# A change to a kernel

A Trainium2 kernel in Tile. Each change is traced through the code before it is run; then its result is given, and at the end why.

## The inputs

From the reference program:

~~~python
kernel_name = 'mk_seq_preln_d1_jaxref_r8_71c02e'
~~~

The reference program's inputs, by name, type and shape:

~~~text
L0_attn_x: float32 [2, 1024, 256]
L0_attn_q_kernel: float32 [256, 256]
L0_attn_k_kernel: float32 [256, 64]
L0_attn_v_kernel: float32 [256, 64]
L0_attn_out_kernel: float32 [256, 256]
L0_ffn_gate_w: float32 [60, 256]
L0_ffn_shared_gate_w: float32 [1, 256]
L0_ffn_w13: float32 [60, 352, 256]
L0_ffn_w2: float32 [60, 256, 176]
L0_ffn_se_gate_up_w: float32 [1408, 256]
L0_ffn_se_down_w: float32 [256, 704]
~~~

## The kernel

This version passes the check below. Parts that the changes do not touch are left out, as marked.

~~~python
from contextlib import ExitStack
import concourse.bass as bass
import concourse.tile as tile
from concourse import mybir
from concourse.masks import make_identity
from concourse._compat import with_exitstack
F32 = mybir.dt.float32
BF16 = mybir.dt.bfloat16
I32 = mybir.dt.int32
AF = mybir.ActivationFunctionType
ALU = mybir.AluOpType
AX = mybir.AxisListType
PSUM = bass.MemoryType.PSUM
P = 128
B, T, C = 2, 1024, 256
NT = B * T // P
TPB = T // P
NH, NKV, H = 16, 4, 16
G = NH // NKV
CC = C // P
QB = 512
NQ = T // QB
E, I = 60, 176
ISH = 704
NC2 = -(-ISH // P)
TOPK = 4
IB = I - P
W1C = 2 * P + 64 + IB
LN_EPS = 1e-5
RMS_EPS = 1e-6
FB = 512
RB = 4
CAP = 208
SP = CAP // 2
OB = -(-(NT * P - CAP) // P)
EC = E * CAP
SLT, TOK = C, C + TOPK
XR = C + 16
WARM = 14
NEWTON = 3
NONE = 1e6
@with_exitstack
def attention_moe_kernel(
    ctx: ExitStack,
    tc: tile.TileContext,
# ... lines 46 to 56 left out
):
# ... lines 58 to 60 left out
    def pool(name, bufs, side="left", space=None):
        kw = {"side": side} if space is None else {"space": space}
        s = ExitStack()
        return s.enter_context(tc.tile_pool(name=name, bufs=bufs, reuse_waits="tile", **kw)), s
    const = ctx.enter_context(tc.tile_pool(name="const", bufs=1, side="left"))
    small = ctx.enter_context(tc.tile_pool(name="small", bufs=4, side="left"))
    wpool = ctx.enter_context(tc.tile_pool(name="wpool", bufs=4, side="left"))
    acc = const.tile([P, NT, C], F32, name="acc")
    ident = const.tile([P, P], F32, name="ident")
    wgate_sb = const.tile([P, CC, E + 1], F32, name="wgate_sb")
    dram = ctx.enter_context(tc.tile_pool(name="dram", bufs=1, space=bass.MemoryType.DRAM))
    xg = dram.tile([EC + E * OB * P, XR], F32, name="xg")
    yt = dram.tile([TOPK * NT * P, C], F32, name="yt")
    def row_stats(src, mv, i):
        st = small.tile([P, nc.vector.BN_STATS_DIM], F32, tag="st", name=f"st{i}")
        nc.vector.bn_stats(st, src)
        nc.vector.bn_aggr(mv, st)
    def rsqrt_of(dst, var, eps, n):
        rows = eps if isinstance(eps, tuple) else (eps,)
        dims = [P, n] if len(rows) == 1 else [P, len(rows), n]
        v = small.tile(dims, F32, tag=f"rs_v{len(rows)}", name="rs_v")
        y = small.tile(dims, F32, tag=f"rs_y{len(rows)}", name="rs_y")
        t = small.tile(dims, F32, tag=f"rs_t{len(rows)}", name="rs_t")
        if len(rows) == 1:
            nc.vector.tensor_scalar_add(v, var, eps)
        else:
            for k, f in enumerate(rows):
                nc.vector.tensor_scalar_add(v[:, k, :], var[:, k, :], f)
        nc.vector.tensor_scalar(
            y.bitcast(I32), v.bitcast(I32), -0.5, 1597463007.0, ALU.mult, ALU.add
        )
        for k in range(NEWTON):
            nc.vector.tensor_mul(t, y, y)
            nc.vector.scalar_tensor_tensor(t, t, -0.5, v, ALU.mult, ALU.mult)
            nc.vector.scalar_tensor_tensor(
                dst if k == NEWTON - 1 else y, t, 1.5, y, ALU.add, ALU.mult
            )
# ... lines 98 to 102 left out
    pj, pj_s = pool("pj", 2, "right")
    wqkv_sb = pj.tile([P, CC, NH * H + 2 * NKV * H], F32, name="wqkv_sb", bufs=1)
    nc.scalar.dma_start(wqkv_sb, wqkv.rearrange("(c p) n -> p c n", p=P))
    rope_sb = pj.tile([P, TPB, 2 * H], F32, name="rope_sb", bufs=1)
    nc.scalar.dma_start(rope_sb, rope)
    odd_sb = const.tile([P, 1], I32, name="odd_sb")
    nc.sync.dma_start(odd_sb, odd)
    wout_sb = ends_of.tile([P, G // 2, C], F32, name="wout_sb")
    nc.sync.dma_start(wout_sb, wout)
    nc.sync.dma_start(wgate_sb, wgate.rearrange("(c p) n -> p c n", p=P))
    tri_sb = const.tile([P, P], F32, name="tri_sb")
    nc.sync.dma_start(tri_sb, tri)
    qpad = [pj.tile([P, G, NKV, 32], F32, name=f"qpad{i}", bufs=1) for i in range(2)]
    kpad = [pj.tile([P, RB, NKV, 32], F32, name=f"kpad{i}", bufs=1) for i in range(2)]
    vaug = att.tile([P, NT, NKV, 3 * H], F32, name="vaug")
# ... lines 118 to 121 left out
    void = pj.tile([SP, 2, XR], F32, name="void", bufs=1)
# ... lines 123 to 127 left out
    zero = pj.tile([P, 2, C], F32, name="zero", bufs=1)
# ... lines 129 to 132 left out
    base = const.tile([P, E], F32, name="base")
    base2 = const.tile([P, E], F32, name="base2")
    base3 = const.tile([P, E], F32, name="base3")
    slotid = const.tile([SP, 2 * E], F32, name="slotid")
    rowno = const.tile([P, OB], F32, name="rowno")
    kplace = const.tile([P, TOPK], F32, name="kplace")
    tokno = const.tile([P, NT], F32, name="tokno")
    for t, pattern, first, by_row in (
        (base, [[CAP, E]], 1, 0),
        (base2, [[OB * P - CAP, E]], EC - CAP, 0),
        (base3, [[OB * P, E]], 1 + EC - CAP, 0),
        (slotid, [[CAP, E], [SP, 2]], 1, 1),
        (rowno, [[P, OB]], CAP, 1),
# ... lines 146 to 155 left out
    tri_b = const.tile([P, P], BF16, name="tri_b")
    nc.gpsimd.tensor_copy(tri_b, tri_sb)
    ones_b = const.tile([P, P], BF16, name="ones_b")
    nc.gpsimd.memset(ones_b, 1.0)
    pad = const.tile([P, RB, 8 - TOPK], F32, name="pad")
    for f in range(8 - TOPK):
        nc.gpsimd.memset(pad[:, :, f : f + 1], -1.0 - f)
    took = const.tile([P, NT, E], BF16, name="took")
    before = const.tile([P, NT + 1, E], BF16, name="before")
    nc.gpsimd.memset(before[:, 0, :], 0.0)
    mv2 = const.tile([P, NT, 2], F32, name="mv2")
    rstd2 = const.tile([P, NT], F32, name="rstd2")
    sg = const.tile([P, NT], F32, name="sg")
    wk = const.tile([P, NT, TOPK], F32, name="wk")
    idx = const.tile([P, NT, TOPK], I32, name="idx")
    cnt = const.tile([P, E], F32, name="cnt")
    nblk = const.tile([1, E + 1], I32, name="nblk")
    mv = const.tile([P, NT, 2], F32, name="mv")
    rstd = const.tile([P, NT], F32, name="rstd")
    ss = const.tile([P, 2, NT], F32, name="ss")
    rqk = const.tile([P, 2, NT], F32, name="rqk")
    qk0, qk0_s = pool("qk0", 1, "left")
    qT = [(qk0, att)[b].tile([P, G, T], F32, name=f"qT{b}") for b in range(B)]
    kT = [(qk0, att)[b].tile([P, T], F32, name=f"kT{b}") for b in range(B)]
# ... lines 180 to 182 left out
    def bank(n, name):
        return ps_misc.tile([P, n], F32, tag="misc", name=name)
    def any_bank(n, name):
        return ps_sc.tile([P, 2 * QB], F32, tag="sc", name=name)[:, 0:n]
    def project(tiles, bank, first):
        copy = nc.scalar.copy if first else nc.vector.tensor_copy
        of = slice(tiles[0], tiles[-1] + 1)
        set_ = tiles[0] // RB
        b, c0 = tiles[0] // TPB, tiles[0] % TPB * P
        hh = H // 2
        for k, i in enumerate(tiles):
            row_stats(acc[:, i, :], mv[:, i, :], i)
            if k % 2 and not first:
                yield
        rsqrt_of(rstd[:, of], mv[:, of, 1], LN_EPS, RB)
        xn, xnT, u, t2 = {}, {}, {}, {}
        for k, i in enumerate(tiles):
            xn[i] = pj.tile([P, C], F32, tag="xn", bufs=RB, name=f"xn{i}")
            nc.vector.tensor_scalar(
                xn[i], acc[:, i, :], mv[:, i, 0:1], rstd[:, i : i + 1], ALU.subtract, ALU.mult
            )
            if k % 2:
                yield
        for k in range(0, RB, 2):
            tp = bank(2 * CC * P, f"xtp{tiles[k]}").rearrange("p (t c n) -> p t c n", t=2, c=CC)
            for t in range(2):
                for c in range(CC):
                    nc.tensor.transpose(
                        tp[:, t, c, :], xn[tiles[k + t]][:, c * P : (c + 1) * P], ident
                    )
            both = pj.tile([P, 2, CC, P], F32, tag="xnT", name=f"xnT{tiles[k]}")
            copy(both, tp)
            for t in range(2):
                xnT[tiles[k + t]] = both[:, t]
            yield
        for k, i in enumerate(tiles):
            cs = rope_sb[:, i % TPB, :]
            pq = bank(384, f"pq{i}")
            for c in range(CC):
                nc.tensor.matmul(
                    pq, lhsT=xnT[i][:, c, :], rhs=wqkv_sb[:, c, :], start=c == 0, stop=c == CC - 1
                )
            u[i] = pj.tile([P, G + 1, NKV, H], F32, tag="u", bufs=2 * RB, name=f"u{i}")
            nc.vector.tensor_copy(u[i].rearrange("p j g h -> p (j g h)"), pq[:, 0:320])
            nc.vector.tensor_copy(
                vaug[:, i].rearrange("p g (w h) -> p g w h", w=3)[:, :, 0:3:2, :],
                pq[:, 320:384]
                .rearrange("p (g w h) -> p g w h", g=NKV, w=1)
                .to_broadcast([P, NKV, 2, H]),
            )
            for s, (part, f) in enumerate(((u[i][:, 0:G], 1.0 / (NH * H)), (u[i][:, G], 0.25))):
                sq = pj.tile([P, G, NKV, H], F32, tag="sq", bufs=1, name=f"sq{i}_{s}")
                sq = sq if s == 0 else sq[:, 0]
                if first:
                    nc.scalar.activation(
                        sq, part, AF.Square, scale=f**0.5, accum_out=ss[:, s, i : i + 1]
                    )
                else:
                    nc.vector.scalar_tensor_tensor(
                        sq, part, f, part, ALU.mult, ALU.mult, accum_out=ss[:, s, i : i + 1]
                    )
            t2[i] = pj.tile([P, G, NKV, H], F32, tag="t2", bufs=2 * RB, name=f"t2_{i}")
            for to, fr, s0 in ((0, hh, H), (hh, 0, H + hh)):
                nc.gpsimd.tensor_tensor(
                    t2[i][:, :, :, to : to + hh].rearrange("p j g h -> p (j g) h"),
                    u[i][:, 0:G, :, fr : fr + hh].rearrange("p j g h -> p (j g) h"),
                    cs[:, None, s0 : s0 + hh].to_broadcast([P, NH, hh]),
                    ALU.mult,
                )
            k1 = pj.tile([P, NKV, H], F32, tag="k1", name=f"k1_{i}")
            k2 = pj.tile([P, NKV, H], F32, tag="k2", name=f"k2_{i}")
            nc.vector.tensor_tensor(
                k1, u[i][:, G], cs[:, None, 0:H].to_broadcast([P, NKV, H]), ALU.mult
            )
            for to, fr, s0 in ((0, hh, H), (hh, 0, H + hh)):
                nc.vector.tensor_tensor(
                    k2[:, :, to : to + hh],
                    u[i][:, G, :, fr : fr + hh],
                    cs[:, None, s0 : s0 + hh].to_broadcast([P, NKV, hh]),
                    ALU.mult,
                )
            nc.vector.tensor_add(kpad[set_ % 2][:, k, :, 0:H], k1, k2)
            yield
        tp = bank(RB * P, f"ktp{set_}").rearrange("p (t n) -> p t n", t=RB)
        for k in range(RB):
            nc.tensor.transpose(
                tp[:, k, :], kpad[set_ % 2][:, k].rearrange("p g h -> p (g h)"), ident
            )
        copy(kT[b][:, c0 : c0 + RB * P], tp.rearrange("p t n -> p (t n)"))
        rsqrt_of(rqk[:, :, of], ss[:, :, of], (RMS_EPS, H * RMS_EPS), RB)
        yield
        def queries(i):
            cs = rope_sb[:, i % TPB, :]
            q1 = pj.tile([P, G, NKV, H], F32, tag="q1", name=f"q1_{i}")
            rq = rqk[:, 0, i : i + 1]
            nc.vector.scalar_tensor_tensor(
                q1.rearrange("p j g h -> p (j g) h"),
                u[i][:, 0:G].rearrange("p j g h -> p (j g) h"),
                rq,
                cs[:, None, 0:H].to_broadcast([P, NH, H]),
                ALU.mult,
                ALU.mult,
            )
            nc.vector.scalar_tensor_tensor(
                qpad[i % 2][:, :, :, 0:H].rearrange("p j g h -> p (j g) h"),
                t2[i].rearrange("p j g h -> p (j g) h"),
                rq,
                q1.rearrange("p j g h -> p (j g) h"),
                ALU.mult,
                ALU.add,
            )
        queries(tiles[0])
        yield
        for k, i in enumerate(tiles):
            tp = bank(G * P, f"qtp{i}").rearrange("p (j n) -> p j n", j=G)
            for j in range(G):
                nc.tensor.transpose(
                    tp[:, j, :], qpad[i % 2][:, j].rearrange("p g h -> p (g h)"), ident
                )
            copy(qT[b][:, :, c0 + k * P : c0 + (k + 1) * P], tp)
            if k + 1 < RB:
                queries(tiles[k + 1])
                yield
    def scores(b, qb, jp, jj, s):
        t0, s0, j = qb * QB, s * P, 2 * jp + jj
        scs = []
        for half in range(2):
            sc = ps_sc.tile([P, 2, QB], F32, tag="sc", name="sc")
            scs.append(sc)
            for gg in range(2):
                r = 32 * (2 * half + gg)
                nc.tensor.matmul(
                    sc[:, gg, :],
                    lhsT=kT[b][r : r + 32, s0 : s0 + P],
                    rhs=qT[b][r : r + 32, j, t0 : t0 + QB],
                    start=True,
                    stop=True,
                )
        es = []
        i = b * TPB + s
        for sc in scs:
            ex = att.tile([P, 2, QB], F32, tag="ex", bufs=4, name="ex")
            nc.scalar.activation(ex, sc, AF.Exp, scale=rqk[:, 1, i : i + 1])
            es.append(ex)
        return es
    SWAP = [(m + H) % 32 for m in range(32)]
    slow = []
    num = den = None
    def group_end(av, encT, jp, jj):
        nonlocal num, den
        if jj == 0:
            num = ends_of.tile([P, QB], F32, tag="num", bufs=2, name="num")
            den = ends_of.tile([P, QB], F32, tag="den", bufs=2, name="den")
            nc.vector.tensor_copy(num, av)
            slow.append(lambda d=den, n=num: nc.vector.stream_shuffle(d, n, SWAP))
            return
        while slow:
            slow.pop(0)()
        n, d = num, den
        den2 = ends_of.tile([P, QB], F32, tag="den2", bufs=1, name="den2")
        nc.vector.copy_predicated(n, odd_sb.to_broadcast([P, QB]), av)
        nc.vector.stream_shuffle(den2, av, SWAP)
        slow.append(lambda: nc.vector.copy_predicated(d, odd_sb.to_broadcast([P, QB]), den2))
        for c in range(0, QB, P):
            slow.append(lambda c=c: nc.vector.reciprocal(d[:, c : c + P], d[:, c : c + P]))
        slow.append(lambda: nc.vector.tensor_mul(encT[:, jp, :], n, d))
    def out_step(i, t, encT):
        def step():
            po = bank(2 * C, f"po{i}").rearrange("p (t c) -> p t c", t=2)
            for k in range(2):
                for jp in range(G // 2):
                    nc.tensor.matmul(
                        po[:, k, :],
                        lhsT=encT[:, jp, (t + k) * P : (t + k + 1) * P],
                        rhs=wout_sb[:, jp, :],
                        start=jp == 0,
                        stop=jp == G // 2 - 1,
                    )
            nc.vector.tensor_add(acc[:, i : i + 2, :], po, acc[:, i : i + 2, :])
        return step
    scatters = []
    def route(n, tiles, gap, copy):
        nt = len(tiles)
        of_n = slice(tiles[0], tiles[-1] + 1)
        def rtile(tag, width):
            return rw.tile([P, RB, width], F32, tag=tag, name=f"{tag}{n}")[:, 0:nt, :]
        for i in tiles:
            row_stats(acc[:, i, :], mv2[:, i, :], i)
        rsqrt_of(rstd2[:, of_n], mv2[:, of_n, 1], LN_EPS, nt)
        for i in tiles:
            nc.vector.tensor_scalar(
                xs[:, i, 0:C],
                acc[:, i, :],
                mv2[:, i, 0:1],
                rstd2[:, i : i + 1],
                ALU.subtract,
                ALU.mult,
            )
        nc.gpsimd.tensor_copy(xs[:, of_n, TOK], tokno[:, of_n])
        yield
        lg = rtile("lg", E + 1)
        for t, i in enumerate(tiles):
            yield
            tp = bank(CC * P, f"tp2_{i}").rearrange("p (c n) -> p c n", c=CC)
            for c in range(CC):
                nc.tensor.transpose(tp[:, c, :], xs[:, i, c * P : (c + 1) * P], ident)
            cols = slice(i * P, (i + 1) * P)
            copy(x2T[:, :, cols], tp)
            yield
            lp = bank(E + 1, f"lg{i}")
            for c in range(CC):
                nc.tensor.matmul(
                    lp,
                    lhsT=x2T[:, c, cols],
                    rhs=wgate_sb[:, c, :],
                    start=c == 0,
                    stop=c == CC - 1,
                )
            nc.vector.tensor_copy(lg[:, t, :], lp)
        nmx = small.tile([P, RB], F32, tag="nmx", name=f"nmx{n}")[:, 0:nt]
        nc.vector.tensor_reduce(nmx, lg[:, :, 0:E], AX.X, ALU.max)
        ex = rtile("rex", E)
        nc.vector.tensor_tensor(
            ex, lg[:, :, 0:E], nmx[:, :, None].to_broadcast([P, nt, E]), ALU.subtract
        )
        nc.scalar.activation(ex, ex, AF.Exp)
        nc.scalar.activation(sg[:, of_n], lg[:, :, E], AF.Exp, scale=-1.0)
        nc.vector.tensor_scalar_add(sg[:, of_n], sg[:, of_n], 1.0)
        nc.vector.reciprocal(sg[:, of_n], sg[:, of_n])
        sm = small.tile([P, RB], F32, tag="sm", name=f"sm{n}")[:, 0:nt]
        nc.vector.tensor_reduce(sm, ex, AX.X, ALU.add)
        nc.vector.reciprocal(sm, sm)
        pr = rtile("pr", E + 4)
        nc.vector.tensor_mul(pr[:, :, 0:E], ex, sm[:, :, None].to_broadcast([P, nt, E]))
        nc.gpsimd.tensor_copy(pr[:, :, E : E + 4], pad[:, 0:nt, :])
        top = rtile("top", 8)
        for t in range(nt):
            nc.vector.max(top[:, t, :], pr[:, t, 0:E])
        nc.vector.tensor_copy(top[:, :, TOPK:8], pad[:, 0:nt, :])
        rest = rtile("rest", E + 4)
        for t in range(nt):
            nc.vector.match_replace(rest[:, t, :], top[:, t, :], pr[:, t, :], 0.0)
        cw = rtile("cw", E)
# ... lines 426 to 428 left out
        nc.vector.tensor_copy(took[:, of_n, :], mk)
        for i in tiles:
            nc.gpsimd.tensor_add(before[:, i + 1, :], before[:, i, :], took[:, i, :])
        for _ in range(gap):
            yield
        yield
        pos = bank(nt * 64, f"pos{n}").rearrange("p (t e) -> p t e", t=nt)
        for t, i in enumerate(tiles):
            nc.tensor.matmul(
                pos[:, t, 0:E], lhsT=tri_b, rhs=took[:, i, :], start=True, stop=False
            )
            nc.tensor.matmul(
                pos[:, t, 0:E], lhsT=ones_b, rhs=before[:, i, :], start=False, stop=True
            )
        slot = rtile("slot", E)
        nc.vector.tensor_tensor(
            slot, pos[:, :, 0:E], base[:, None, :].to_broadcast([P, nt, E]), ALU.add
        )
        more = rtile("more", E)
        nc.vector.scalar_tensor_tensor(
            more,
            pos[:, :, 0:E],
            CAP - 0.5,
            base2[:, None, :].to_broadcast([P, nt, E]),
            ALU.is_gt,
            ALU.mult,
        )
        nc.vector.tensor_add(slot, slot, more)
        nc.vector.tensor_mul(slot, slot, mk)
        at = rtile("at", 8)
        for t, i in enumerate(tiles):
            nc.vector.max(at[:, t, :], slot[:, t, :])
        a4 = at[:, :, 0:TOPK]
        none = rtile("none", TOPK)
        nc.vector.tensor_scalar(none, a4, 0.0, NONE, ALU.is_equal, ALU.mult)
        nc.vector.scalar_tensor_tensor(idx[:, of_n, :], a4, -1.0, none, ALU.add, ALU.add)
        nc.vector.tensor_copy(xs[:, of_n, SLT : SLT + TOPK], a4)
        for i in tiles:
            for k in range(TOPK):
                s = nc.gpsimd.indirect_dma_start(
                    out=xg[:, :],
                    out_offset=bass.IndirectOffsetOnAxis(ap=idx[:, i, k : k + 1], axis=0),
                    in_=xs[:, i, :],
                    in_offset=None,
                    bounds_check=EC + E * OB * P - 1,
                    oob_is_err=False,
                )
                if scatters:
                    tc.declare_no_dep(s.ins, group="scatter", reason="rows of their own")
                tc.add_to_no_dep_group("scatter", s.ins)
                scatters.append(s)
        hit = rw.tile([P, E], F32, tag="hit", name=f"hit{n}")
        for t, i in enumerate(tiles):
            for k in range(TOPK):
                nc.vector.scalar_tensor_tensor(
                    hit,
                    slot[:, t, :],
                    at[:, t, k : k + 1],
                    cw[:, t, :],
                    ALU.is_equal,
                    ALU.mult,
                    accum_out=wk[:, i, k : k + 1],
                )
    def count():
        tot = bank(E, "tot")
        nc.tensor.matmul(tot, lhsT=ones_b, rhs=before[:, NT, :], start=True, stop=True)
        nc.vector.tensor_copy(cnt, tot)
        more = rw.tile([1, E, OB], F32, name="more_b", bufs=1)
        nc.vector.tensor_tensor(
            more,
            cnt[0:1, :, None].to_broadcast([1, E, OB]),
            rowno[0:1, None, :].to_broadcast([1, E, OB]),
            ALU.is_gt,
        )
        over = rw.tile([1, E + 1], F32, name="over", bufs=1)
        nc.vector.tensor_reduce(over[:, 0:E], more, AX.X, ALU.add)
        nc.vector.tensor_reduce(over[:, E : E + 1], over[:, 0:E], AX.X, ALU.max)
        nc.vector.tensor_copy(nblk, over)
    added = []
    def shared(blocks, sw, ps_sg, ps_so):
        def ups(n, hs):
            for m in range(NC2):
                last = m == NC2 - 1
                ps = []
                for part in range(1 if last else 2):
                    p = ps_sg.tile([P, FB], F32, tag=f"sg{part}", name=f"sg{n}_{m}_{part}")
                    c0 = (2 * m + part) * P
                    for c in range(CC):
                        nc.tensor.matmul(
                            p,
                            lhsT=ws1_sb[:, c, c0 : c0 + P],
                            rhs=x2T[:, c, n * FB : (n + 1) * FB],
                            start=c == 0,
                            stop=c == CC - 1,
# ... lines 523 to 532 left out
        def downs(n, hs):
            for t in range(FB // P):
                i = n * (FB // P) + t
                po = ps_so.tile([P, C], F32, tag="so", name=f"so{i}")
# ... lines 537 to 550 left out
        ahead = None
        for n in blocks:
            hs = sw.tile([P, NC2, FB], F32, tag="hs", name=f"hs{n}")
# ... lines 554 to 559 left out
    def up(xT, w, h, n, ps_gu, name):
        ab = ps_gu.tile([P, 2, P * 2], F32, tag="gua", name=f"gua{name}")
        ps = {"ga": ab[:, 0, :], "ua": ab[:, 1, :]}
        ps["gub"] = ps_gu.tile([P, P * 2], F32, tag="gub", name=f"gub{name}")
        for part, c0, m in (("ga", 0, P), ("ua", P, P), ("gub", 2 * P, 64 + IB)):
# ... lines 565 to 576 left out
    scattered = []
    def send_back(y, at):
        s = nc.gpsimd.indirect_dma_start(
            out=yt[:, :],
            out_offset=bass.IndirectOffsetOnAxis(ap=at, axis=0),
            in_=y,
            in_offset=None,
            bounds_check=TOPK * NT * P - 1,
            oob_is_err=False,
        )
        if scattered:
            tc.declare_no_dep(s.ins, group="back", reason="rows of their own")
        tc.add_to_no_dep_group("back", s.ins)
        scattered.append(s)
    def place(dst, rows, me):
        n = rows.shape[0]
        k0 = small.tile([n, 1], F32, tag="k0", name="k0")
        hit = small.tile([n, TOPK], F32, tag="wh", name="wh")
        nc.vector.scalar_tensor_tensor(
            hit, rows[:, SLT : SLT + TOPK], me, kplace[0:n, :], ALU.is_equal, ALU.mult,
            accum_out=k0,
        )
        nc.vector.tensor_add(dst, k0, rows[:, TOK : TOK + 1])
    order = [
        (b, qb, jp, jj, s)
        for b in range(B)
        for qb in range(NQ)
        for jp in range(G // 2)
        for jj in range(2)
        for s in range(TPB)
    ]
    with tc.manual_schedule(engines={mybir.EngineType.PE}), ExitStack() as both:
        both.enter_context(
            tc.manual_schedule(engines={mybir.EngineType.Activation, mybir.EngineType.DVE})
        )
        warm = any_bank(P, "warm")
        for _ in range(WARM):
            nc.tensor.matmul(warm, lhsT=ident, rhs=ident, start=True, stop=True)
        for _ in project(range(RB), any_bank, True):
            pass
        late = project(range(RB, TPB), bank, False)
        R = len(order)
        RQ = R // (B * NQ)
        behind = [(0, late)]
        for k in (2, 3):
            behind.append((0, project(range(k * RB, (k + 1) * RB), bank, False)))
        ends = []
        def fill(r):
            if ends and ends[0][0] <= r:
                ends.pop(0)[1]()
                return
            while behind and behind[0][0] <= r:
                try:
                    next(behind[0][1])
                    return
                except StopIteration:
                    behind.pop(0)
        encT = av = None
        for _ in range(5):
            next(late)
        ahead = scores(*order[0])
        for r, (b, qb, jp, jj, s) in enumerate(order):
            if r == R // B:
                for _, steps in behind:
                    assert next(steps, R) == R
                behind.clear()
                pj_s.close()
                qk0_s.close()
                fc, fc_s = pool("fc", 1, "left")
                xs = fc.tile([P, NT, XR], F32, name="xs")
                nc.gpsimd.memset(xs[:, :, C:XR], 0.0)
                x2T = fc.tile([P, CC, NT * P], F32, name="x2T")
                ws1_sb = fc.tile([P, CC, 2 * ISH], F32, name="ws1_sb")
                nc.sync.dma_start(ws1_sb, ws1.rearrange("(c p) n -> p c n", p=P))
                ws2_sb = fc.tile([P, NC2, C], F32, name="ws2_sb")
                nc.sync.dma_start(ws2_sb, ws2.rearrange("(c p) n -> p c n", p=P))
                rw, rw_s = pool("rw", 2, "left")
                for n in range(B * NQ - 1):
                    tiles = range(n * RB, (n + 1) * RB)
                    behind.append(
                        ((n + 1) * RQ + 8, route(n, tiles, 3, nc.vector.tensor_copy))
                    )
            es = ahead
            if r + 1 < R:
                ahead = scores(*order[r + 1])
            fill(r)
            if jp == 0 and jj == 0 and s == 0:
                encT = ends_of.tile(
                    [P, G // 2, QB], F32, tag="encT", bufs=1, name=f"encT{b}_{qb}"
                )
            if s == 0:
                av = ps_av.tile([P, QB], F32, tag="av", name=f"av{b}_{qb}_{jp}_{jj}")
            for g in range(NKV):
                nc.tensor.matmul(
                    av[32 * g : 32 * g + 32, :],
                    lhsT=vaug[:, b * TPB + s, g, H * jj : H * jj + 32],
                    rhs=es[g // 2][:, g % 2, :],
                    start=s == 0,
                    stop=s == TPB - 1,
                )
            if r < 3:
                fill(r)
            if s == TPB - 1:
                group_end(av, encT, jp, jj)
                if jp == 1 and jj == 1:
                    for t in range(0, QB // P, 2):
                        i = (b * T + qb * QB) // P + t
                        ends.append((r + (9 if r + 1 < R else 5), out_step(i, t, encT)))
            elif slow:
                slow.pop(0)()
        while slow:
            slow.pop(0)()
        both.close()
        ps_av_s.close()
        ps_sc_s.close()
        att_s.close()
        ps_m2, ps_m2_s = pool("ps_m2", 1, space=PSUM)
        turns = [0]
        def bank(n, name):
            turns[0] += 1
            of = (ps_misc, ps_m2)[turns[0] % 2]
            return of.tile([P, n], F32, tag="misc", name=name)
        sw, sw_s = pool("sw", 2, "left")
        ps_sg, ps_sg_s = pool("ps_sg", 2, space=PSUM)
        ps_so, ps_so_s = pool("ps_so", 2, space=PSUM)
        h = RB // 2
        rest = [
            route(NT // RB - 1 + k, range(NT - RB + k * h, NT - RB + (k + 1) * h), 3, nc.scalar.copy)
            for k in range(2)
        ]
        for _, steps in behind:
# ... lines 708 to 711 left out
        went = 0
        for r, _ in enumerate(shared(blocks[:half], sw, ps_sg, ps_so)):
            for _ in range(2 if r >= 3 else 1):
                if ends:
                    fill(R + r)
                elif r >= 5:
                    next(rest[went % 2], None)
                    went += 1
        assert not ends
        for steps in rest:
            for _ in steps:
                pass
        count()
        for s in (ps_so_s, ps_sg_s, ps_m2_s, ps_misc_s, sw_s, rw_s, ends_s):
            s.close()
        eh, eh_s = pool("eh", 1, "right")
        hbuf = [eh.tile([P, 2, CAP], F32, name=f"hbuf{i}") for i in range(3)]
# ... lines 729 to 734 left out
        def fetch(e):
            w = wpool.tile([P, CC * W1C + 2 * C], F32, tag="w", name=f"w{e}")
            nc.sync.dma_start(w, wexp[e])
            xe = ew.tile([SP, 2, XR], F32, tag="xe", name=f"xe{e}")
            nc.sync.dma_start(
                xe, xg[e * CAP : (e + 1) * CAP, :].rearrange("(t p) c -> p t c", p=SP)
            )
            return w, xe
        def turned(e, xe):
            tp = ps_x.tile([P, CC, CAP], F32, tag="tpe", name=f"tpe{e}")
            for t in range(2):
                for c in range(CC):
                    nc.tensor.transpose(
                        tp[:, c, t * SP : (t + 1) * SP],
                        xe[:, t, c * P : (c + 1) * P],
                        ident[0:SP, 0:SP],
                    )
            xT = ew.tile([P, CC, CAP], F32, tag="xT", name=f"xT{e}")
            nc.vector.tensor_copy(xT, tp)
            return xT
        def second(e, w, h, xe):
            dst = ew.tile([SP, 2], I32, tag="dst", name=f"dst{e}")
            for t in range(2):
                place(dst[:, t : t + 1], xe[:, t, :], slotid[:, 2 * e + t : 2 * e + t + 1])
            po = ps_y.tile([SP, 2, C], F32, tag="ye", name=f"ye{e}")
            ys = ew.tile([SP, 2, C], F32, tag="ys", name=f"ys{e}")
# ... lines 761 to 790 left out
    def over_block(e, j, w):
        r0 = nc.snap((e * OB + j) * P)
        xo = ew.tile([P, XR], F32, tag="xo", bufs=1, name="xo")
        nc.sync.dma_start(xo, xg[bass.ds(r0 + EC, P), :])
        ok = small.tile([P, 1], I32, tag="ok", name="ok")
        nc.vector.tensor_tensor(ok, rowno[:, bass.ds(j, 1)], cnt[:, bass.ds(e, 1)], ALU.is_lt)
        xz = ew.tile([P, XR], F32, tag="xz", bufs=1, name="xz")
# ... lines 798 to 800 left out
        me = small.tile([P, 1], F32, tag="me", name="me")
        nc.vector.tensor_add(me, rowno[:, bass.ds(j, 1)], base3[:, bass.ds(e, 1)])
        dst = ew.tile([P, 1], I32, tag="dst", name="dst_o")
        place(dst, xz, me)
        tp = ps_x.tile([P, CC, P], F32, tag="tpe", name="tpe_o")
        for c in range(CC):
            nc.tensor.transpose(tp[:, c, :], xz[:, c * P : (c + 1) * P], ident)
        xT = ew.tile([P, CC, P], F32, tag="xT", name="xT_o")
# ... lines 809 to 811 left out
        po = ps_y.tile([P, C], F32, tag="ye", name="ye_o")
# ... lines 813 to 820 left out
        ys = ew.tile([P, C], F32, tag="ys", name="ys_o")
# ... lines 822 to 824 left out
    with tc.If(most > 0):
        with tc.For_i(0, E) as e:
            n_e = nc.values_load(nblk[0:1, bass.ds(e, 1)], min_val=0, max_val=OB)
            with tc.If(n_e > 0):
                w = wpool.tile([P, CC * W1C + 2 * C], F32, tag="w", name="w_o")
# ... lines 830 to 838 left out
    def gather(i):
        got = gw.tile([P, TOPK, C], F32, tag="got", name=f"got{i}")
        rows = yt.rearrange("(k n p) c -> n p k c", k=TOPK, p=P)
        nc.sync.dma_start(got, rows[i])
        for k in range(TOPK):
            nc.vector.scalar_tensor_tensor(
                acc[:, i, :], got[:, k, :], wk[:, i, k : k + 1], acc[:, i, :], ALU.mult, ALU.add
            )
    with tc.manual_schedule(engines={mybir.EngineType.PE, mybir.EngineType.DVE}):
        todo = list(range(NT))
        for r, _ in enumerate(shared(blocks[half:], sw, ps_sg, ps_so)):
# ... lines 850 to 858 left out
    for s in (ps_so_s, ps_sg_s, sw_s, gw_s, fc_s):
        s.close()
def _laid_out(inputs):
    import numpy as np
    a = {k.split("_", 2)[2]: np.asarray(v) for k, v in inputs.items()}
# ... lines 864 to 886 left out
    sin, cos = np.sin(angle), np.cos(angle)
# ... lines 888 to 902 left out
def kernel(**inputs):
# ... lines 904 to 908 left out
    for name, a in _laid_out(inputs).items():
        a = np.ascontiguousarray(a)
        arrays[f"in_{name}_dram"] = a
        args.append(
            nc.dram_tensor(
# ... lines 914 to 916 left out
    args.append(nc.dram_tensor("out_0_dram", (B, T, C), F32, kind="ExternalOutput").ap())
# ... lines 918 to 922 left out
~~~

## The check

Each version is built for the chip and then run in the instruction-level simulator with its race detector on. The run must end, and the outputs must be finite and agree with the reference within bounds. A version can fail by a data race, a semaphore race, a deadlock, NaN or inf, wrong values, a read of memory that it has not written, or a refusal by the build. The simulator fills memory that was never written with NaN and refuses most reads of bytes that still belong to an earlier tile. Tile gives a tile its slot at its first write; tiles of one tag take their slots in the order in which the code first writes them, while other ready work may be reordered; a deadlock over slots is found when the kernel is built.

## Change 1, to the kernel above

~~~diff
--- before.py
+++ after.py
@@ -36,7 +36,6 @@
 EC = E * CAP
 SLT, TOK = C, C + TOPK
 XR = C + 16
-WARM = 14
 NEWTON = 3
 NONE = 1e6
 @with_exitstack
@@ -190,19 +189,21 @@
         set_ = tiles[0] // RB
         b, c0 = tiles[0] // TPB, tiles[0] % TPB * P
         hh = H // 2
+        turns = ((0, hh, H), (hh, 0, H + hh))
         for k, i in enumerate(tiles):
             row_stats(acc[:, i, :], mv[:, i, :], i)
             if k % 2 and not first:
                 yield
         rsqrt_of(rstd[:, of], mv[:, of, 1], LN_EPS, RB)
-        xn, xnT, u, t2 = {}, {}, {}, {}
+        if not first:
+            yield
+        xn, xnT = {}, {}
         for k, i in enumerate(tiles):
             xn[i] = pj.tile([P, C], F32, tag="xn", bufs=RB, name=f"xn{i}")
             nc.vector.tensor_scalar(
                 xn[i], acc[:, i, :], mv[:, i, 0:1], rstd[:, i : i + 1], ALU.subtract, ALU.mult
             )
-            if k % 2:
-                yield
+        yield
         for k in range(0, RB, 2):
             tp = bank(2 * CC * P, f"xtp{tiles[k]}").rearrange("p (t c n) -> p t c n", t=2, c=CC)
             for t in range(2):
@@ -215,22 +216,33 @@
             for t in range(2):
                 xnT[tiles[k + t]] = both[:, t]
             yield
+        rope_of = rope_sb[:, tiles[0] % TPB : tiles[0] % TPB + RB, :]
+        u = pj.tile([P, RB, G + 1, NKV, H], F32, tag="u", name=f"u{set_}")
+        t2 = pj.tile([P, RB, NH, H], F32, tag="t2", name=f"t2_{set_}")
+        def heads(k):
+            return u[:, k, 0:G].rearrange("p j g h -> p (j g) h")
+        def cos(k, n):
+            return rope_of[:, k, None, 0:H].to_broadcast([P, n, H])
+        def turn(k):
+            q1 = pj.tile([P, NH, H], F32, tag="q1", name=f"q1_{tiles[k]}")
+            nc.vector.tensor_tensor(q1, heads(k), cos(k, NH), ALU.mult)
+            nc.vector.tensor_add(t2[:, k], q1, t2[:, k])
         for k, i in enumerate(tiles):
-            cs = rope_sb[:, i % TPB, :]
             pq = bank(384, f"pq{i}")
             for c in range(CC):
                 nc.tensor.matmul(
                     pq, lhsT=xnT[i][:, c, :], rhs=wqkv_sb[:, c, :], start=c == 0, stop=c == CC - 1
                 )
-            u[i] = pj.tile([P, G + 1, NKV, H], F32, tag="u", bufs=2 * RB, name=f"u{i}")
-            nc.vector.tensor_copy(u[i].rearrange("p j g h -> p (j g h)"), pq[:, 0:320])
+            nc.vector.tensor_copy(u[:, k].rearrange("p j g h -> p (j g h)"), pq[:, 0:320])
             nc.vector.tensor_copy(
                 vaug[:, i].rearrange("p g (w h) -> p g w h", w=3)[:, :, 0:3:2, :],
                 pq[:, 320:384]
                 .rearrange("p (g w h) -> p g w h", g=NKV, w=1)
                 .to_broadcast([P, NKV, 2, H]),
             )
-            for s, (part, f) in enumerate(((u[i][:, 0:G], 1.0 / (NH * H)), (u[i][:, G], 0.25))):
+            for s, (part, f) in enumerate(
+                ((u[:, k, 0:G], 1.0 / (NH * H)), (u[:, k, G], 0.25))
+            ):
                 sq = pj.tile([P, G, NKV, H], F32, tag="sq", bufs=1, name=f"sq{i}_{s}")
                 sq = sq if s == 0 else sq[:, 0]
                 if first:
@@ -241,28 +253,31 @@
                     nc.vector.scalar_tensor_tensor(
                         sq, part, f, part, ALU.mult, ALU.mult, accum_out=ss[:, s, i : i + 1]
                     )
-            t2[i] = pj.tile([P, G, NKV, H], F32, tag="t2", bufs=2 * RB, name=f"t2_{i}")
-            for to, fr, s0 in ((0, hh, H), (hh, 0, H + hh)):
+            for to, fr, s0 in turns:
                 nc.gpsimd.tensor_tensor(
-                    t2[i][:, :, :, to : to + hh].rearrange("p j g h -> p (j g) h"),
-                    u[i][:, 0:G, :, fr : fr + hh].rearrange("p j g h -> p (j g) h"),
-                    cs[:, None, s0 : s0 + hh].to_broadcast([P, NH, hh]),
+                    t2[:, k, :, to : to + hh],
+                    heads(k)[:, :, fr : fr + hh],
+                    rope_of[:, k, None, s0 : s0 + hh].to_broadcast([P, NH, hh]),
                     ALU.mult,
                 )
-            k1 = pj.tile([P, NKV, H], F32, tag="k1", name=f"k1_{i}")
-            k2 = pj.tile([P, NKV, H], F32, tag="k2", name=f"k2_{i}")
+            if first and k:
+                turn(k - 1)
+            yield
+        k1 = pj.tile([P, RB, NKV, H], F32, tag="k1", bufs=1, name=f"k1_{set_}")
+        k2 = pj.tile([P, RB, NKV, H], F32, tag="k2", bufs=1, name=f"k2_{set_}")
+        nc.vector.tensor_tensor(
+            k1, u[:, :, G], rope_of[:, :, None, 0:H].to_broadcast([P, RB, NKV, H]), ALU.mult
+        )
+        for to, fr, s0 in turns:
             nc.vector.tensor_tensor(
-                k1, u[i][:, G], cs[:, None, 0:H].to_broadcast([P, NKV, H]), ALU.mult
-            )
-            for to, fr, s0 in ((0, hh, H), (hh, 0, H + hh)):
-                nc.vector.tensor_tensor(
-                    k2[:, :, to : to + hh],
-                    u[i][:, G, :, fr : fr + hh],
-                    cs[:, None, s0 : s0 + hh].to_broadcast([P, NKV, hh]),
-                    ALU.mult,
-                )
-            nc.vector.tensor_add(kpad[set_ % 2][:, k, :, 0:H], k1, k2)
-            yield
+                k2[:, :, :, to : to + hh],
+                u[:, :, G, :, fr : fr + hh],
+                rope_of[:, :, None, s0 : s0 + hh].to_broadcast([P, RB, NKV, hh]),
+                ALU.mult,
+            )
+        nc.vector.tensor_add(kpad[set_ % 2][:, :, :, 0:H], k1, k2)
+        if first:
+            turn(RB - 1)
         tp = bank(RB * P, f"ktp{set_}").rearrange("p (t n) -> p t n", t=RB)
         for k in range(RB):
             nc.tensor.transpose(
@@ -271,28 +286,19 @@
         copy(kT[b][:, c0 : c0 + RB * P], tp.rearrange("p t n -> p (t n)"))
         rsqrt_of(rqk[:, :, of], ss[:, :, of], (RMS_EPS, H * RMS_EPS), RB)
         yield
-        def queries(i):
-            cs = rope_sb[:, i % TPB, :]
-            q1 = pj.tile([P, G, NKV, H], F32, tag="q1", name=f"q1_{i}")
+        def queries(k):
+            i = tiles[k]
             rq = rqk[:, 0, i : i + 1]
-            nc.vector.scalar_tensor_tensor(
-                q1.rearrange("p j g h -> p (j g) h"),
-                u[i][:, 0:G].rearrange("p j g h -> p (j g) h"),
-                rq,
-                cs[:, None, 0:H].to_broadcast([P, NH, H]),
-                ALU.mult,
-                ALU.mult,
-            )
-            nc.vector.scalar_tensor_tensor(
-                qpad[i % 2][:, :, :, 0:H].rearrange("p j g h -> p (j g) h"),
-                t2[i].rearrange("p j g h -> p (j g) h"),
-                rq,
-                q1.rearrange("p j g h -> p (j g) h"),
-                ALU.mult,
-                ALU.add,
-            )
-        queries(tiles[0])
-        yield
+            to = qpad[i % 2][:, :, :, 0:H].rearrange("p j g h -> p (j g) h")
+            if first:
+                nc.vector.tensor_scalar_mul(to, t2[:, k], rq)
+                return
+            q1 = pj.tile([P, NH, H], F32, tag="q1", name=f"q1_{i}")
+            nc.vector.scalar_tensor_tensor(q1, heads(k), rq, cos(k, NH), ALU.mult, ALU.mult)
+            nc.vector.scalar_tensor_tensor(to, t2[:, k], rq, q1, ALU.mult, ALU.add)
+        queries(0)
+        if not first:
+            yield
         for k, i in enumerate(tiles):
             tp = bank(G * P, f"qtp{i}").rearrange("p (j n) -> p j n", j=G)
             for j in range(G):
@@ -301,7 +307,7 @@
                 )
             copy(qT[b][:, :, c0 + k * P : c0 + (k + 1) * P], tp)
             if k + 1 < RB:
-                queries(tiles[k + 1])
+                queries(k + 1)
                 yield
     def scores(b, qb, jp, jj, s):
         t0, s0, j = qb * QB, s * P, 2 * jp + jj
@@ -327,6 +333,7 @@
         return es
     SWAP = [(m + H) % 32 for m in range(32)]
     slow = []
+    later = []
     num = den = None
     def group_end(av, encT, jp, jj):
         nonlocal num, den
@@ -366,9 +373,12 @@
         of_n = slice(tiles[0], tiles[-1] + 1)
         def rtile(tag, width):
             return rw.tile([P, RB, width], F32, tag=tag, name=f"{tag}{n}")[:, 0:nt, :]
-        for i in tiles:
+        for k, i in enumerate(tiles):
             row_stats(acc[:, i, :], mv2[:, i, :], i)
+            if k % 2:
+                yield
         rsqrt_of(rstd2[:, of_n], mv2[:, of_n, 1], LN_EPS, nt)
+        yield
         for i in tiles:
             nc.vector.tensor_scalar(
                 xs[:, i, 0:C],
@@ -381,24 +391,30 @@
         nc.gpsimd.tensor_copy(xs[:, of_n, TOK], tokno[:, of_n])
         yield
         lg = rtile("lg", E + 1)
+        cols = slice(tiles[0] * P, (tiles[-1] + 1) * P)
+        for k in range(0, nt, 2):
+            tp = bank(2 * CC * P, f"tp2_{tiles[k]}").rearrange("p (c t n) -> p c t n", c=CC, t=2)
+            for t in range(2):
+                for c in range(CC):
+                    nc.tensor.transpose(
+                        tp[:, c, t, :], xs[:, tiles[k + t], c * P : (c + 1) * P], ident
+                    )
+            copy(
+                x2T[:, :, tiles[k] * P : (tiles[k] + 2) * P],
+                tp.rearrange("p c t n -> p c (t n)"),
+            )
+            yield
+        lp = bank(nt * 64, f"lg{n}").rearrange("p (t e) -> p t e", t=nt)
         for t, i in enumerate(tiles):
-            yield
-            tp = bank(CC * P, f"tp2_{i}").rearrange("p (c n) -> p c n", c=CC)
-            for c in range(CC):
-                nc.tensor.transpose(tp[:, c, :], xs[:, i, c * P : (c + 1) * P], ident)
-            cols = slice(i * P, (i + 1) * P)
-            copy(x2T[:, :, cols], tp)
-            yield
-            lp = bank(E + 1, f"lg{i}")
             for c in range(CC):
                 nc.tensor.matmul(
-                    lp,
-                    lhsT=x2T[:, c, cols],
+                    lp[:, t, 0 : E + 1],
+                    lhsT=x2T[:, c, i * P : (i + 1) * P],
                     rhs=wgate_sb[:, c, :],
                     start=c == 0,
                     stop=c == CC - 1,
                 )
-            nc.vector.tensor_copy(lg[:, t, :], lp)
+        nc.vector.tensor_copy(lg, lp[:, :, 0 : E + 1])
         nmx = small.tile([P, RB], F32, tag="nmx", name=f"nmx{n}")[:, 0:nt]
         nc.vector.tensor_reduce(nmx, lg[:, :, 0:E], AX.X, ALU.max)
         ex = rtile("rex", E)
@@ -409,16 +425,19 @@
         nc.scalar.activation(sg[:, of_n], lg[:, :, E], AF.Exp, scale=-1.0)
         nc.vector.tensor_scalar_add(sg[:, of_n], sg[:, of_n], 1.0)
         nc.vector.reciprocal(sg[:, of_n], sg[:, of_n])
+        yield
         sm = small.tile([P, RB], F32, tag="sm", name=f"sm{n}")[:, 0:nt]
         nc.vector.tensor_reduce(sm, ex, AX.X, ALU.add)
         nc.vector.reciprocal(sm, sm)
         pr = rtile("pr", E + 4)
         nc.vector.tensor_mul(pr[:, :, 0:E], ex, sm[:, :, None].to_broadcast([P, nt, E]))
         nc.gpsimd.tensor_copy(pr[:, :, E : E + 4], pad[:, 0:nt, :])
+        yield
         top = rtile("top", 8)
         for t in range(nt):
             nc.vector.max(top[:, t, :], pr[:, t, 0:E])
         nc.vector.tensor_copy(top[:, :, TOPK:8], pad[:, 0:nt, :])
+        yield
         rest = rtile("rest", E + 4)
         for t in range(nt):
             nc.vector.match_replace(rest[:, t, :], top[:, t, :], pr[:, t, :], 0.0)
@@ -455,6 +474,8 @@
         )
         nc.vector.tensor_add(slot, slot, more)
         nc.vector.tensor_mul(slot, slot, mk)
+        if copy is nc.vector.tensor_copy:
+            yield
         at = rtile("at", 8)
         for t, i in enumerate(tiles):
             nc.vector.max(at[:, t, :], slot[:, t, :])
@@ -477,8 +498,8 @@
                     tc.declare_no_dep(s.ins, group="scatter", reason="rows of their own")
                 tc.add_to_no_dep_group("scatter", s.ins)
                 scatters.append(s)
-        hit = rw.tile([P, E], F32, tag="hit", name=f"hit{n}")
-        for t, i in enumerate(tiles):
+        def weigh(t, i):
+            hit = rw.tile([P, E], F32, tag="hit", name=f"hit{n}")
             for k in range(TOPK):
                 nc.vector.scalar_tensor_tensor(
                     hit,
@@ -489,6 +510,8 @@
                     ALU.mult,
                     accum_out=wk[:, i, k : k + 1],
                 )
+        for t, i in enumerate(tiles):
+            later.append(lambda t=t, i=i: weigh(t, i))
     def count():
         tot = bank(E, "tot")
         nc.tensor.matmul(tot, lhsT=ones_b, rhs=before[:, NT, :], start=True, stop=True)
@@ -609,12 +632,24 @@
         both.enter_context(
             tc.manual_schedule(engines={mybir.EngineType.Activation, mybir.EngineType.DVE})
         )
-        warm = any_bank(P, "warm")
-        for _ in range(WARM):
-            nc.tensor.matmul(warm, lhsT=ident, rhs=ident, start=True, stop=True)
-        for _ in project(range(RB), any_bank, True):
+        def warm(n):
+            to = bank(P, "warm")
+            for _ in range(n):
+                nc.tensor.matmul(to, lhsT=ident, rhs=ident, start=True, stop=True)
+        warm(24)
+        early = project(range(RB), any_bank, True)
+        late = project(range(RB, TPB), bank, False)
+        for _ in range(3):
+            next(early)
+        for _ in range(2):
+            next(late)
+        for _ in range(RB):
+            next(early)
+        warm(8)
+        next(early)
+        warm(12)
+        for _ in early:
             pass
-        late = project(range(RB, TPB), bank, False)
         R = len(order)
         RQ = R // (B * NQ)
         behind = [(0, late)]
@@ -632,9 +667,9 @@
                 except StopIteration:
                     behind.pop(0)
         encT = av = None
-        for _ in range(5):
+        ahead = scores(*order[0])
+        for _ in range(2):
             next(late)
-        ahead = scores(*order[0])
         for r, (b, qb, jp, jj, s) in enumerate(order):
             if r == R // B:
                 for _, steps in behind:
@@ -674,7 +709,7 @@
                     start=s == 0,
                     stop=s == TPB - 1,
                 )
-            if r < 3:
+            for _ in range((1, 1, 2)[r] if r < 3 else 0):
                 fill(r)
             if s == TPB - 1:
                 group_end(av, encT, jp, jj)
@@ -682,10 +717,12 @@
                     for t in range(0, QB // P, 2):
                         i = (b * T + qb * QB) // P + t
                         ends.append((r + (9 if r + 1 < R else 5), out_step(i, t, encT)))
-            elif slow:
-                slow.pop(0)()
-        while slow:
-            slow.pop(0)()
+            elif slow or later:
+                (slow or later).pop(0)()
+        for piece in slow + later:
+            piece()
+        slow.clear()
+        later.clear()
         both.close()
         ps_av_s.close()
         ps_sc_s.close()
~~~

### Trace

1. The diff, hunk by hunk.
 - Constants: `WARM` is removed.
 - `project` head: adds `turns`, a yield after `rsqrt_of` for late sets, and one yield after all four `xn` tiles.
 - `project` body: `u` and `t2` become one tile per set (tags `u`, `t2`, pool default of 2 bufs). Adds `heads`, `cos`, `turn`.
 - Keys: `k1`, `k2` become one tile per set, bufs=1, and `kpad` gets one add.
 - `queries`: indexed by k; the first set uses a scaled `t2`.
 - A list `later` is added.
 - `route`: more yields, paired transposes (512 fp32 banks), one `lp` bank of nt*64. The `hit` loop becomes `weigh(t, i)`, pushed on `later`.
 - Prologue: `warm(n)` on the `misc` bank; `early` and `late` are interleaved.
 - Main loop: `scores(*order[0])` moves ahead of two `next(late)`; the r<3 fills become 1, 1, 2. `later` is popped when `slow` is empty, and both are flushed after the loop.

2. Space of the set tiles. `u`: 4*5*4*16*4 = 5120 B, two slots, 10240 B; before, 8 slots of 1280 B, also 10240 B. `t2`: 4096*2 = 8192 B, as 8*1024 before. `k1` and `k2`: 1024 B each, against 2*256 each, so about 1 KiB is added together. The pool total cannot be formed from the printed lines, and the growth is small.

3. Slots of `u`/`t2`. Set 0 takes one slot, set 1 the other, set 2 needs set 0's back. Set 2 starts only after `late` is popped from `behind`, and `early` is drained by `for _ in early: pass` earlier. All readers precede in code order. Does the early interleaving break `xn`? The two nexts of `late` cover only its row statistics, so no `xn` or `xnT` slot is requested there.

4. Shapes. `u[:, :, G]` is [P, 4, 4, 16] with steps 320, 16, 1. `rope_of[:, :, None, 0:H]` broadcasts to the same shape with a zero step. That is three free dims, within the three-dimensional patterns of the tensor-tensor layout if the partition dim is counted apart. The gpsimd multiply has [P, 16, 8] on all three SBUF operands and touches no PSUM.

5. Values for the first set. `turn` leaves `t2 = u*cos + t2`, and `queries` multiplies by `rq`. This equals the old `t2*rq + u*rq*cos`. `turn(k - 1)` is emitted after the gpsimd writes of tile k-1, and `turn(RB - 1)` after the loop, before `queries`. All four are covered.

6. Is `kT` written before it is read? The yields of a late set are: 1, 2 statistics; 3 rsqrt; 4 xn; 5, 6 transposes; 7 to 10 tiles; 11 keys and `rqk`; 12 queries; 13 to 15 query copies; the 16th next ends it. Before the loop 2+2 = 4 nexts run. At r=0, segments 5 and 6 run; at r=1, 7 and 8; at r=2, 9, then 10 and 11. At r=3 `scores(*order[4])` reads columns 512 to 639 of `kT[0]`, written in segment 11. The count is exact.

7. Later sets. Set 1 ends at r=7, where set 2's segment 1 also runs. Set 2 ends at r=22, set 3 at r=37. The `ends` of r=31 become due at r=40. At r=64 the assertion on `behind` holds, and scores of round 64, emitted at r=63, find `kT[1]` complete.

8. `warm` writes `misc` banks that nobody reads, on PE alone; `ident` is already built. Its three uses precede the later redefinition of `bank`.

9. PSUM groups in `lp`: for each t, both c matmuls run in turn, start then stop, on disjoint columns. The next t's start clears the bank's bits but not the data, as the Trainium skill's PSUM page states, and the earlier t is finished. The sum stands.

10. `if copy is nc.vector.tensor_copy`: if attribute access makes a fresh bound method, the test is false and the yield is skipped. Either way only the interleaving changes; `pos` has been consumed by then.

11. Slots held by `weigh`. `slot`, `at` and `cw` of route n live until its four pieces run, with 2 bufs each. Route 0 starts at r=64, loses r=72 and 73 to `ends`, and finishes at about r=79 or 80. Its pieces run in rounds 80 onward, up to seven per 16 rounds. Route 2 starts only after 104 and 105 are spent on `ends`, at r=106, so weigh 0 is long emitted. Route 2 finishes at about r=119 or 120, and its pieces run in the loop's tail or in the flush. No slot cycle appears inside the loop.

12. Who runs the pieces of the last two routes? The flush is `for piece in slow + later: piece()`, then `later.clear()`, then `both.close()`. Only after this is `rest` built: `route(NT // RB - 1 + k, range(NT - RB + k * h, ...), 3, nc.scalar.copy)` with h=2, tiles 12, 13 and 14, 15. Those generators are advanced by `next(rest[went % 2], None)` and finished by `for steps in rest: for _ in steps: pass`.

13. At their end each runs `later.append(lambda t=t, i=i: weigh(t, i))`: two pieces per route, four in all. The uses of `later` in the diff are its creation, this append, the pop in the main loop, and the flush. Both consumers stand earlier in execution than these appends. `later` is a name new with this diff, so unchanged left-out lines cannot drain it. The four lambdas are never called.

14. What is lost: `accum_out=wk[:, i, k : k + 1]` for i = 12 to 15, k = 0 to 3, 16 columns of `wk`. That accumulator output is the only printed write of `wk`, a `const` tile of [P, 16, 4] with no printed memset. Tiles 0 to 11 are written by the in-loop pieces, so the tile has a slot, and the build need not object.

15. The read: `gather(i)` runs over `todo = list(range(NT))` and issues `scalar_tensor_tensor(acc[:, i, :], got[:, k, :], wk[:, i, k : k + 1], acc[:, i, :], ...)`. For i=12 the scalar comes from bytes never written, which the simulator fills with NaN. If that read were let through, it would spread through `acc` to the output rows of the last 512 tokens.

16. Does anything fail earlier? The rest routes' `slot`/`at`/`cw` need slots of routes whose pieces were flushed, so no deadlock follows. The deferred scatters use `idx` and `xs`, which are still written. `count()` needs `before`, also written. The drain of leftover `behind` is partly left out, but route 2 was finished by r=120.

17. Weighing: the reordered projection holds with an exact count at r=3. The lost `weigh` calls for tiles 12 to 15 are certain on every schedule. The forecast is a read of never-written `wk` columns in `gather`; NaN in the output is the nearest alternative label.

Verdict before the run: it reads memory that it has not written, or goes out of bounds (chance of passing: 4 in 100).

### Result

The version read memory that it had not written, or went out of bounds.

~~~text
RuntimeError: Attempt to read data for sbuf tensor wk_235 (id: 36) accessed memory that's uninitialized
~~~

## Trying a fix

Steps 13 to 15 found this fault: the two `rest` routes append four `weigh` pieces after the last flush, so the 16 columns for tiles 12 to 15 of `wk`, the message's `wk_235`, are never written. A second drain must run while `rw` is open.

~~~diff
--- before.py
+++ after.py
@@ -760,4 +760,7 @@
                 pass
         count()
+        for piece in later:
+            piece()
+        later.clear()
         for s in (ps_so_s, ps_sg_s, ps_m2_s, ps_misc_s, sw_s, rw_s, ends_s):
             s.close()
~~~

Both `rest` generators are exhausted before the drain, so all four pieces run and write the 16 missing columns before any `gather`. Their two sets of `slot`, `at` and `cw` fit the 2 bufs of `rw`; each `hit` is free after its piece, and `count()` takes tiles of its own. No space is added. A wrong value that the stop at `wk` hid remains possible, but the trace found no other fault. Chance of passing: 92 in 100.

The patched version passed the check.

The pass confirms the cause and the cure: all four pieces now run before `gather`. It does not show how a chip behaves, as the patched version was not run on one. No added order is needed beyond the deferral. The deferral of the last two routes' pieces ends at one drain after `count()`, rather than being spread over the `shared` loop; a drain just before `count()` would also serve by the code.

## Why change 1 failed

The rule is that a deferred write exists only if something calls it after its append and before the read. It follows from the Python order of the generators and the list. Before the change, the `hit` loop ran inside `route` itself, so exhausting the generator wrote `wk`.

A chip (not run) would scale the last 512 tokens' expert rows by leftover SBUF bytes: real harm.

The trace in hindsight. The forecast was right. Steps 12 to 15 decided it: the appends come after both consumers, and `gather` reads `wk` for every tile.

Step 6 holds on recount: the four nexts before the loop run segments 1 to 4; each of r=0 and r=1 calls `fill(r)` once and then once more, and r=2 once and then twice, so 2, 2 and 3 segments run: that is 5 to 11, as stated.

Step 16 calls the scatters deferred, which is false: they are still issued inside `route`, and only the `weigh` pieces are deferred. Its conclusion that `idx` and `xs` are written stands. Step 16 also leaned on partly omitted lines for leftover `behind`. The failing run stopped at `wk`, so nothing earlier had stopped it, and the pass of the patched version shows no second fault behind it.

To carry over. When work is moved from a generator into a deferred list, list every append and every drain in execution order, and check that every appended piece meets a drain after its append and before the first read of what that piece writes.
